# Software pipelining of the row-wise layer-norm stages (LN1, LN2 and the third norm) in the post-attention row generator

A Trainium2 kernel in raw Bass for eight cores, reviewed for correctness before it was run.

## The reference

~~~python
import numpy as np
import jax
import jax.numpy as jnp
def _softmax(x, axis=-1):
    return jax.nn.softmax(x, axis=axis)
def _gelu(x):
    return jax.nn.gelu(x, approximate=True)
def _silu(x):
    return jax.nn.silu(x)
def _sigmoid(x):
    return jax.nn.sigmoid(x)
def _layernorm(x, axis=-1, eps=1e-5):
    m = jnp.mean(x, axis=axis, keepdims=True)
    v = jnp.var(x, axis=axis, keepdims=True)
    return (x - m) / jnp.sqrt(v + eps)
def _scatter_add(tgt, idx, src, axis=0):
    return tgt.at[idx].add(src)
def _segment_sum(src, seg, n):
    return jax.ops.segment_sum(src, seg, n)
kernel_name = 'mk_macaron_d1_jaxref_1024_383fa0'
def setup_inputs(seed: int = 0):
    np.random.seed(seed)
    _w = jnp.asarray
    def _L0_attn_setup():
        import jax, jax.numpy as jnp
        import numpy as np
        D_MODEL = 1024
        H = 16
        LN_EPS = 1e-05
        def _layernorm(x, g, b):
            mu = jnp.mean(x, axis=-1, keepdims=True)
            var = jnp.mean(jnp.square(x - mu), axis=-1, keepdims=True)
            return (x - mu) * jax.lax.rsqrt(var + LN_EPS) * g + b
        def _attention(tokens, Wq, bq, Wk, bk, Wv, bv, Wo, bo, dist_scale):
            B, T, D = tokens.shape
            dh = D // H
            q = (tokens @ Wq + bq).reshape(B, T, H, dh)
            k = (tokens @ Wk + bk).reshape(B, T, H, dh)
            v = (tokens @ Wv + bv).reshape(B, T, H, dh)
            S = jnp.einsum('bthd,buhd->btuh', q, k)
            pos = jnp.arange(T)
            dist = jnp.abs(pos[None, :] - pos[:, None]).astype(S.dtype)
            S = S - dist_scale * dist[None, :, :, None]
            mask_uh = jnp.triu(jnp.ones((T, H), bool), k=1)
            S = jnp.where(mask_uh[None, None, :, :], -jnp.inf, S)
            S = S / jnp.sqrt(jnp.asarray(dh, S.dtype))
            P = jax.nn.softmax(S, axis=2)
            A = jnp.einsum('btuh,buhd->bthd', P, v).reshape(B, T, D)
            return A @ Wo + bo
        key = jax.random.key(seed)
        ks = jax.random.split(key, 16)
        B, T, D = (2, 2048, D_MODEL)
        d_ff = 4 * D
        s = 1.0 / np.sqrt(D)
        sf = 1.0 / np.sqrt(d_ff)
        return {'tokens': jax.random.normal(ks[0], (B, T, D), jnp.float32), 'Wq': jax.random.normal(ks[1], (D, D), jnp.float32) * s, 'bq': jnp.zeros((D,), jnp.float32), 'Wk': jax.random.normal(ks[2], (D, D), jnp.float32) * s, 'bk': jnp.zeros((D,), jnp.float32), 'Wv': jax.random.normal(ks[3], (D, D), jnp.float32) * s, 'bv': jnp.zeros((D,), jnp.float32), 'Wo': jax.random.normal(ks[4], (D, D), jnp.float32) * s, 'bo': jnp.zeros((D,), jnp.float32), 'dist_scale': jnp.asarray(0.01, jnp.float32), 'W1': jax.random.normal(ks[5], (D, d_ff), jnp.float32) * s, 'b1': jnp.zeros((d_ff,), jnp.float32), 'W2': jax.random.normal(ks[6], (d_ff, D), jnp.float32) * sf, 'b2': jnp.zeros((D,), jnp.float32), 'ln1_g': jnp.ones((D,), jnp.float32), 'ln1_b': jnp.zeros((D,), jnp.float32), 'ln2_g': jnp.ones((D,), jnp.float32), 'ln2_b': jnp.zeros((D,), jnp.float32)}
    _L0_attn_in = _L0_attn_setup()
    def _L0_ffn_setup():
        import jax, jax.numpy as jnp
        import numpy as np
        D_MODEL = 1024
        EXPERT_DIM = 512
        N_EXPERTS = 8
        TOP_K = 2
        def _sq_relu(h):
            return jnp.square(jax.nn.relu(h))
        key = jax.random.key(seed)
        ks = jax.random.split(key, 6)
        s = 0.02
        x = jax.random.normal(ks[0], (2, 2048, D_MODEL), dtype=jnp.float32)
        Ws1 = jax.random.normal(ks[1], (D_MODEL, EXPERT_DIM), dtype=jnp.float32) * s
        Ws2 = jax.random.normal(ks[2], (EXPERT_DIM, D_MODEL), dtype=jnp.float32) * s
        W1 = jax.random.normal(ks[3], (N_EXPERTS, D_MODEL, EXPERT_DIM), dtype=jnp.float32) * s
        W2 = jax.random.normal(ks[4], (N_EXPERTS, EXPERT_DIM, D_MODEL), dtype=jnp.float32) * s
        Wr = jax.random.normal(ks[5], (D_MODEL, N_EXPERTS), dtype=jnp.float32) * s
        return {'x': x, 'Ws1': Ws1, 'Ws2': Ws2, 'W1': W1, 'W2': W2, 'Wr': Wr}
    _L0_ffn_in = _L0_ffn_setup()
    _d = {
        "L0_attn_tokens": _L0_attn_in["tokens"],
        "L0_attn_Wq": _L0_attn_in["Wq"],
        "L0_attn_bq": _L0_attn_in["bq"],
        "L0_attn_Wk": _L0_attn_in["Wk"],
        "L0_attn_bk": _L0_attn_in["bk"],
        "L0_attn_Wv": _L0_attn_in["Wv"],
        "L0_attn_bv": _L0_attn_in["bv"],
        "L0_attn_Wo": _L0_attn_in["Wo"],
        "L0_attn_bo": _L0_attn_in["bo"],
        "L0_attn_dist_scale": _L0_attn_in["dist_scale"],
        "L0_attn_W1": _L0_attn_in["W1"],
        "L0_attn_b1": _L0_attn_in["b1"],
        "L0_attn_W2": _L0_attn_in["W2"],
        "L0_attn_b2": _L0_attn_in["b2"],
        "L0_attn_ln1_g": _L0_attn_in["ln1_g"],
        "L0_attn_ln1_b": _L0_attn_in["ln1_b"],
        "L0_attn_ln2_g": _L0_attn_in["ln2_g"],
        "L0_attn_ln2_b": _L0_attn_in["ln2_b"],
        "L0_ffn_Ws1": _L0_ffn_in["Ws1"],
        "L0_ffn_Ws2": _L0_ffn_in["Ws2"],
        "L0_ffn_W1": _L0_ffn_in["W1"],
        "L0_ffn_W2": _L0_ffn_in["W2"],
        "L0_ffn_Wr": _L0_ffn_in["Wr"],
    }
    _x0 = _d["L0_attn_tokens"]
    _d["L0_attn_tokens"] = jax.random.normal(jax.random.fold_in(jax.random.key(seed), 1), (8, 2048, 1024), dtype=_x0.dtype)
    del _x0
    return _d
def reference(L0_attn_tokens, L0_attn_Wq, L0_attn_bq, L0_attn_Wk, L0_attn_bk, L0_attn_Wv, L0_attn_bv, L0_attn_Wo, L0_attn_bo, L0_attn_dist_scale, L0_attn_W1, L0_attn_b1, L0_attn_W2, L0_attn_b2, L0_attn_ln1_g, L0_attn_ln1_b, L0_attn_ln2_g, L0_attn_ln2_b, L0_ffn_Ws1, L0_ffn_Ws2, L0_ffn_W1, L0_ffn_W2, L0_ffn_Wr):
    def _L0_attn_ref(tokens, Wq, bq, Wk, bk, Wv, bv, Wo, bo, dist_scale, W1, b1, W2, b2, ln1_g, ln1_b, ln2_g, ln2_b):
        import jax, jax.numpy as jnp
        import numpy as np
        D_MODEL = 1024
        H = 16
        LN_EPS = 1e-05
        def _layernorm(x, g, b):
            mu = jnp.mean(x, axis=-1, keepdims=True)
            var = jnp.mean(jnp.square(x - mu), axis=-1, keepdims=True)
            return (x - mu) * jax.lax.rsqrt(var + LN_EPS) * g + b
        def _attention(tokens, Wq, bq, Wk, bk, Wv, bv, Wo, bo, dist_scale):
            B, T, D = tokens.shape
            dh = D // H
            q = (tokens @ Wq + bq).reshape(B, T, H, dh)
            k = (tokens @ Wk + bk).reshape(B, T, H, dh)
            v = (tokens @ Wv + bv).reshape(B, T, H, dh)
            S = jnp.einsum('bthd,buhd->btuh', q, k)
            pos = jnp.arange(T)
            dist = jnp.abs(pos[None, :] - pos[:, None]).astype(S.dtype)
            S = S - dist_scale * dist[None, :, :, None]
            mask_uh = jnp.triu(jnp.ones((T, H), bool), k=1)
            S = jnp.where(mask_uh[None, None, :, :], -jnp.inf, S)
            S = S / jnp.sqrt(jnp.asarray(dh, S.dtype))
            P = jax.nn.softmax(S, axis=2)
            A = jnp.einsum('btuh,buhd->bthd', P, v).reshape(B, T, D)
            return A @ Wo + bo
        x_attn = _attention(tokens, Wq, bq, Wk, bk, Wv, bv, Wo, bo, dist_scale)
        x = _layernorm(tokens + x_attn, ln1_g, ln1_b)
        y = jax.nn.relu(x @ W1 + b1) @ W2 + b2
        z = _layernorm(y + x, ln2_g, ln2_b)
        return z
    def _L0_ffn_ref(x, Ws1, Ws2, W1, W2, Wr):
        import jax, jax.numpy as jnp
        import numpy as np
        D_MODEL = 1024
        EXPERT_DIM = 512
        N_EXPERTS = 8
        TOP_K = 2
        def _sq_relu(h):
            return jnp.square(jax.nn.relu(h))
        shape = x.shape
        xf = x.reshape(-1, D_MODEL)
        out_shared = _sq_relu(xf @ Ws1) @ Ws2
        logits = xf @ Wr
        top_vals, top_idx = jax.lax.top_k(logits, TOP_K)
        rw = jax.nn.softmax(top_vals.astype(jnp.float32), axis=-1).astype(x.dtype)
        onehot = jax.nn.one_hot(top_idx, N_EXPERTS, dtype=x.dtype)
        prob = jnp.einsum('tk,tke->te', rw, onehot)
        prob = jnp.trunc(prob)
        h = _sq_relu(jnp.einsum('td,edf->tef', xf, W1))
        y = jnp.einsum('tef,efd->ted', h, W2)
        out_routed = jnp.einsum('ted,te->td', y, prob)
        return (out_shared + out_routed).reshape(shape)
    x = L0_attn_tokens
    x = x + 0.5 * _L0_ffn_ref(_layernorm(x, axis=-1), L0_ffn_Ws1, L0_ffn_Ws2, L0_ffn_W1, L0_ffn_W2, L0_ffn_Wr)
    x = x + _L0_attn_ref(_layernorm(x, axis=-1), L0_attn_Wq, L0_attn_bq, L0_attn_Wk, L0_attn_bk, L0_attn_Wv, L0_attn_bv, L0_attn_Wo, L0_attn_bo, L0_attn_dist_scale, L0_attn_W1, L0_attn_b1, L0_attn_W2, L0_attn_b2, L0_attn_ln1_g, L0_attn_ln1_b, L0_attn_ln2_g, L0_attn_ln2_b)
    x = x + 0.5 * _L0_ffn_ref(_layernorm(x, axis=-1), L0_ffn_Ws1, L0_ffn_Ws2, L0_ffn_W1, L0_ffn_W2, L0_ffn_Wr)
    return x
~~~

## The kernel before

This version passed the check below.

Parts that the change does not touch are left out, as marked.

~~~python
import contextlib
import itertools
import numpy as np
import concourse.bass as bass
import concourse.mybir as mybir
from concourse.bass_utils import run_bass_kernel_spmd
F32 = mybir.dt.float32
BF16 = mybir.dt.bfloat16
I32 = mybir.dt.int32
AF = mybir.ActivationFunctionType
ALU = mybir.AluOpType
AX = mybir.AxisListType
T = 2048
D = 1024
NDC = 8
NE = 8
FE = 512
FF = 4096
NT = 16
WIDE = 3968
LN_EPS = 1e-5
VCOLS = 2048 + 15 * 1536
# ... lines 23 to 28 left out
class Seg:
    def __init__(self, tag):
        self.tag = tag
        self.steps = []
        self.ctr = {}
    def on(self, eng, fn, wait=(), inc=True):
        tok = None
        name = None
        if inc:
            name = self.tag + "_" + eng
            self.ctr[name] = self.ctr.get(name, 0) + 1
            tok = (name, self.ctr[name])
        self.steps.append((eng, fn, tuple(w for w in wait if w), (name, 1) if inc else None))
        return tok
    def dma(self, eng, sem, out, in_, wait=(), slow=False, transpose=False):
        name = self.tag + "_q" + sem
# ... lines 45 to 49 left out
        else:
            fn = lambda e: e.dma_start(out, in_, allow_slow_non_contiguous=slow)
        self.steps.append((eng, fn, tuple(w), (name, 16)))
        return (name, prev + 16)
    def all_tokens(self):
        return [(n, v) for n, v in self.ctr.items() if v > 0]
    def play(self, eng_name, eng, sems, seen):
        for (e, fn, waits, inc) in self.steps:
# ... lines 58 to 63 left out
            ins = fn(eng)
            if inc is not None:
                ins.then_inc(sems[inc[0]], inc[1])
class Kern:
    def __init__(self):
        self.nc = bass.Bass("TRN2", target_bir_lowering=False)
    def declare(self):
        nc = self.nc
        def din(name, shape, dtype=F32):
            return nc.dram_tensor(name, shape, dtype, kind="ExternalInput").ap()
        def dint(name, shape, dtype):
            return nc.dram_tensor(name, shape, dtype, kind="Internal").ap()
# ... lines 76 to 93 left out
        self.out_d = nc.dram_tensor("out", [T, D], F32, kind="ExternalOutput").ap()
# ... lines 95 to 103 left out
    def buffers(self, es):
        nc = self.nc
        sb = lambda name, shape, dtype: es.enter_context(nc.sbuf_tensor(name, shape, dtype))
# ... lines 107 to 114 left out
        self.Y = sb("Y", [128, 4 * D], F32)
        self.XT = sb("XT", [128, D], F32)
        self.SG = sb("SG", [128, 2 * D], BF16)
        self.RG = sb("RG", [128, 4 * 4096], BF16)
# ... lines 119 to 127 left out
        self.PS = es.enter_context(nc.psum_tensor("PS", [128, 4096], F32))
        sm = self.sm
        self.cst = sm[:, 0:8]
        self.cols = sm[:, 8:64]
        self.bqc = sm[:, 8:16]
        self.bkc = sm[:, 16:24]
        self.b1c = sm[:, 24:56]
        self.bvc = sm[:, 56:64]
        self.bns = [sm[:, 64:76], sm[:, 76:88]]
        self.mv1 = sm[:, 88:120]
        self.mv2 = sm[:, 120:152]
        self.rs2 = sm[:, 152:168]
        self.nm2 = sm[:, 168:184]
        self.ring6 = sm[:, 184:280]
        self.ac = sm[:, 280:281]
        self.nmb = sm[:, 281:282]
        self.flag = sm[0:1, 282:284]
        self.fm = sm[:, 284:286]
        self.ones = sm[:, 286:287]
        r = self.rt
        self.LT = r[:, 0:128]
        self.PR = r[:, 128:256]
        self.eq1 = r[:, 256:384]
        self.v1 = r[:, 384:400]
        self.v2 = r[:, 400:416]
        self.rd = r[:, 416:432]
        self.rden = r[:, 432:448]
        self.rw = r[:, 448:464]
        self.rp1 = r[:, 464:480]
    def bank(self, i):
        return self.PS[:, 512 * i:512 * (i + 1)]
    def slot(self, k):
        return self.RG[:, 4096 * (k % 4):4096 * (k % 4 + 1)]
    def xnT1(self, dc, lo, n):
        return self.KT[:, T * dc + lo:T * dc + lo + n]
    def xnT2(self, dc, lo, n):
        c = 512 * dc + lo % 512
        return self.xnT2q(lo // 512)[:, c:c + n]
    def xnT2q(self, q):
        half = self.H1[:, :] if q < 2 else self.Y[:, :].bitcast(BF16)
        return half[:, 4096 * (q % 2):4096 * (q % 2) + 4096]
    def xnT2tile(self, i):
        return self.xnT2q(i // 4).rearrange("p (c t) -> p c t", c=8)[:, :, 128 * (i % 4):128 * (i % 4) + 128]
    def small(self):
        k = self.rk % 16
        self.rk += 1
        return [self.ring6[:, 6 * k + j:6 * k + j + 1] for j in range(6)]
    def ln_stats(self, s, src, mv, wait):
        k = self.bk % 2
        self.bk += 1
        b = self.bns[k]
        s.on("vector", lambda e: e.bn_stats(b[:, 0:6], src[:, 0:512]), wait=list(wait) + [self.bns_done[k]])
        yield 0.69
        t = s.on("vector", lambda e: e.bn_stats(b[:, 6:12], src[:, 512:1024]))
        t = s.on("vector", lambda e: e.bn_aggr(mv, b[:, 0:12]), wait=[t])
        self.bns_done[k] = t
        self.t_stats = t
        yield 0.9
    def ln_rs(self, s, mv, rs, tmp, wait):
        t = s.on("scalar", lambda e: e.activation(tmp, mv[:, 1:2], AF.Ln, bias=LN_EPS, scale=1.0),
                 wait=list(wait) + [self.tok_consts])
        return s.on("scalar", lambda e: e.activation(rs, tmp, AF.Exp, bias=0.0, scale=-0.5), wait=[t])
    def ln_nm(self, s, mv, rs, nm, ng, t_rs):
        t = s.on("vector", lambda e: e.tensor_scalar_mul(ng, mv[:, 0:1], -1.0), wait=[self.t_stats])
        return s.on("scalar", lambda e: e.activation(nm, ng, AF.Identity, bias=0.0, scale=rs), wait=[t, t_rs])
    def mm(self, s, out, lhsT, rhs, first, last, wait=(), inc=False):
        return s.on("tensor", lambda e: e.matmul(out, lhsT, rhs, start=first, stop=last,
                                                 skip_group_check=True), wait=wait, inc=inc)
    def router(self, s, wait, k):
        LT3 = self.LT.rearrange("p (t e) -> p t e", e=8)
        eq3 = self.eq1.rearrange("p (t e) -> p t e", e=8)
        PR3 = self.PR.rearrange("p (t e) -> p t e", e=8)
        bc = lambda a: a.unsqueeze(2).broadcast_to([128, 16, 8])
        last = [None]
        def v(fn, w=()):
            last[0] = s.on("vector", fn, wait=[last[0]] + list(w))
            return last[0]
        v(lambda e: e.tensor_reduce(self.v1, LT3, AX.X, ALU.max), list(wait))
        v(lambda e: e.tensor_tensor(eq3, LT3, bc(self.v1), ALU.is_ge))
        v(lambda e: e.scalar_tensor_tensor(self.LT, self.eq1, -1e30, self.LT, ALU.mult, ALU.add))
        v(lambda e: e.tensor_reduce(self.v2, LT3, AX.X, ALU.max))
        t = v(lambda e: e.tensor_sub(self.rd, self.v2, self.v1))
        te = s.on("scalar", lambda e: e.activation(self.rd, self.rd, AF.Exp), wait=[t])
        v(lambda e: e.tensor_single_scalar(self.rden, self.rd, 1.0, ALU.add), [te])
        v(lambda e: e.reciprocal(self.rw, self.rden))
        v(lambda e: e.tensor_single_scalar(self.rp1, self.rw, 1.0, ALU.is_ge))
        v(lambda e: e.tensor_mul(self.rw, self.rd, self.rw))
        v(lambda e: e.tensor_single_scalar(self.rw, self.rw, 1.0, ALU.is_ge))
        v(lambda e: e.tensor_tensor(PR3, LT3, bc(self.v2), ALU.is_ge))
        v(lambda e: e.tensor_tensor(PR3, PR3, bc(self.rw), ALU.mult))
        v(lambda e: e.tensor_tensor(eq3, eq3, bc(self.rp1), ALU.mult))
        v(lambda e: e.tensor_add(self.PR, self.PR, self.eq1))
        fm = self.fm[:, k:k + 1]
        return v(lambda e: e.tensor_reduce(fm, self.PR, AX.X, ALU.max))
    def router_flag(self, s, t, bank_wait, k, ps):
        fm = self.fm[:, k:k + 1]
        tm = self.mm(s, ps[0:1, 0:1], fm, self.ones[:, 0:1], True, True,
                     wait=[t, self.tok_ones] + list(bank_wait), inc=True)
        return s.on("vector", lambda e: e.tensor_copy(self.flag[:, k:k + 1], ps[0:1, 0:1]), wait=[tm])
    def experts(self, s, xnT, rows_d, after_tile):
# ... lines 228 to 230 left out
        accs = self.VV[:, 8192:16384].bitcast(F32)
        tmp = self.VV[:, 16384:18432].bitcast(F32)
        up_last = down_last = acc = th = None
        bank_free = [None] * 8
        row_st = None
        for tb in range(4):
            for ex in range(NE):
# ... lines 238 to 240 left out
                for fc in range(4):
# ... lines 242 to 245 left out
                    hf = h[:, 512 * fc:512 * fc + 512]
                    tr = s.on("scalar", lambda e, hf=hf, ps=ps: e.activation(hf, ps, AF.Relu), wait=[up_last, down_last])
                    bank_free[fc] = tr
                    hs.append(s.on("vector", lambda e, hf=hf: e.tensor_mul(hf, hf, hf), wait=[tr]))
                k = 0
                for tt in range(4):
                    for dh in range(2):
# ... lines 253 to 261 left out
                        if ex == 0:
                            acc = s.on("vector", lambda e, dst=dst, ps=ps, col=col: e.tensor_single_scalar(
                                dst, ps, col, ALU.mult), wait=[down_last, row_st])
                        else:
                            acc = s.on("vector", lambda e, dst=dst, ps=ps, col=col: e.scalar_tensor_tensor(
                                dst, ps, col, dst, ALU.mult, ALU.add), wait=[down_last, acc])
                        bank_free[b] = acc
            for tt in range(4):
                i = 4 * tb + tt
                tl = s.dma("sync", "x", tmp, rows_d[128 * i:128 * i + 128, :], wait=[row_st, acc])
                ta = s.on("vector", lambda e, tt=tt: e.scalar_tensor_tensor(
                    tmp, accs[:, D * tt:D * tt + D], 0.5, tmp, ALU.mult, ALU.add), wait=[tl])
                row_st = s.dma("sync", "st", rows_d[128 * i:128 * i + 128, :], tmp, wait=[ta])
                if after_tile is not None:
                    row_st = after_tile(i, tmp, ta, row_st)
    def relayer(self, s):
        def tile_again(i, tmp, ta, st):
            mv = self.mv2[:, 2 * i:2 * i + 2]
            rs = self.rs2[:, i:i + 1]
            nm = self.nm2[:, i:i + 1]
            c = self.small()
            for _ in self.ln_stats(s, tmp, mv, [ta]):
                pass
            t = self.ln_rs(s, mv, rs, c[0], [self.t_stats])
            t = self.ln_nm(s, mv, rs, nm, c[1], t)
            sg = self.SG[:, 0:D]
            tx = s.on("scalar", lambda e: e.activation(sg, tmp, AF.Identity, bias=nm, scale=rs), wait=[t, st])
            return s.dma("sync", "tr", self.xnT2tile(i), sg, wait=[tx], transpose=True)
        return tile_again
    def phase_a(self, s):
        nc = self.nc
        self.bns_done = [None, None]
        self.rk = 0
        self.bk = 0
        for i, cval in enumerate([LN_EPS, -0.5, 0.125, -12.0, -1.0, 1e-30]):
# ... lines 297 to 303 left out
        x_tok = []
        def load(lo, hi, eng="sync"):
            for i in range(lo, hi):
                x_tok.append(s.dma(eng, "x%d" % i, xs[i], self.x0_d[128 * i:128 * i + 128, :]))
        sws1 = self.VV[:, 16896:20992]
        sws2 = self.VV[:, 20992:25088]
# ... lines 310 to 312 left out
        tws = s.dma("gpsimd", "ws1", as8(sws1), self.Ws1_d.rearrange("(c p) f -> p c f", p=128))
        tds = s.dma("sync", "ds", self.ac, self.ds_d.broadcast_to([128, 1]))
        tcol = s.dma("sync", "cols", self.cols, self.cols_d)
        self.tok_cols = tcol
        load(4, 16)
# ... lines 318 to 325 left out
        twd = s.dma("gpsimd", "wide", wide, self.widea_d)
        tr1a = s.dma("sync", "ra", self.XT[0:1, :], self.rows_d[1:2, :])
        tr1b = s.dma("sync", "rb", self.GC[0:1, 0:D], self.rows_d[3:4, :])
        stag = [self.SG[:, 0:D], self.SG[:, D:2 * D]] + [self.EB[:, D * k:D * k + D] for k in range(4)]
        ns = len(stag)
        stag_free = [None] * ns
        sk = [0]
        tr1 = [None] * NT
# ... lines 334 to 342 left out
        tdp = [None]
        def rows_stats(i, mv, c, wait):
            for _ in self.ln_stats(s, xs[i], mv, wait):
                pass
            return s.on("vector", lambda e: e.tensor_scalar_mul(c[1], mv[:, 0:1], -1.0), wait=[self.t_stats])
        def rows_out(i, mv, rs, nm, c, t):
            t = self.ln_rs(s, mv, rs, c[0], [t])
            t = s.on("scalar", lambda e: e.activation(nm, c[1], AF.Identity, bias=0.0, scale=rs), wait=[t])
            k = sk[0] % ns
            sk[0] += 1
            t = s.on("scalar", lambda e: e.activation(stag[k], xs[i], AF.Identity, bias=nm, scale=rs),
                     wait=[t, stag_free[k]])
            return k, t
        def stats1(i):
# ... lines 357 to 399 left out
        def relu(j):
            b, fc = j // 4, j % 4
            bk, tm = ups[j]
            hf = self.AT[:, 2048 * (b % 2) + 512 * fc:2048 * (b % 2) + 512 * fc + 512]
            tr = s.on("scalar", lambda e: e.activation(hf, self.bank(bk), AF.Relu), wait=[tm, hs_free[b % 2]])
            bank_free[bk] = tr
            ups[j] = tr
# ... lines 407 to 428 left out
        def stats2(i):
            for dh in range(2):
                bk, tm = downs[i][dh]
                xh = xs[i][:, 512 * dh:512 * dh + 512]
                t = s.on("vector", lambda e, xh=xh, ps=self.bank(bk): e.scalar_tensor_tensor(
                    xh, ps, 0.5, xh, ALU.mult, ALU.add), wait=[tm])
                bank_free[bk] = t
            c = self.small()
            half2[i] = c, rows_stats(i, self.mv2[:, 2 * i:2 * i + 2], c, [t])
            spill[i] = s.dma("sync", "sp%d" % (i % 8), self.x1_d[128 * i:128 * i + 128, :], xs[i], wait=[t])
        def apply2(i):
            c, t = half2[i]
            k, tn = rows_out(i, self.mv2[:, 2 * i:2 * i + 2], self.rs2[:, i:i + 1], self.nm2[:, i:i + 1], c, t)
            tr2[i] = stag_free[k] = s.dma("sync", "tr%d" % k, self.xnT2tile(i), stag[k],
                                          wait=[tn, tdp[0] if i >= 8 else None], transpose=True)
            x_left[i] = [tn, spill[i]]
        def value(j):
# ... lines 446 to 455 left out
        def table():
            ta = s.on("vector", lambda e: e.tensor_scalar_mul(self.ac, self.ac, -0.125), wait=[tds])
            tb = s.on("vector", lambda e: e.tensor_scalar_mul(self.nmb, self.ac, 2047.0), wait=[ta])
            tb = s.on("vector", lambda e: e.tensor_scalar(self.nmb, self.nmb, 0.0, -1.0, ALU.max, ALU.mult), wait=[tb])
            self.tok_bq = s.on("vector", lambda e: e.tensor_scalar_mul(self.bqc, self.bqc, 0.125), wait=[tcol])
            self.tok_bq = s.on("vector", lambda e: e.tensor_copy(self.wr[:, 64:72], self.bvc), wait=[tcol])
# ... lines 462 to 503 left out
        trw = s.on("vector", lambda e: e.tensor_add(self.XT[0:1, :], self.XT[0:1, :], self.GC[0:1, 0:D]),
                   wait=[tr1a, tr1b])
        self.tok_row3 = s.dma("sync", "rc", self.rowc_d, self.XT[0:1, :], wait=[trw])
        self.tok_gb = s.dma("sync", "gb", self.GB, self.rowc_d.broadcast_to([128, D]),
                            wait=[self.tok_row3] + x_left[15])
# ... lines 509 to 551 left out
    def ring_load(self, s, freed_by):
# ... lines 553 to 559 left out
        if kind is None:
            tok = s.dma("gpsimd", "rq", as8(dst), piece(self.Wq_d, 0, 1), wait=[freed_by])
        elif kind == "ga":
            tok = s.dma("sync", sem, dst.bitcast(F32).rearrange("p (r d) -> p r d", r=2),
                        src.unsqueeze(0).broadcast_to([128, 2, D]), wait=[freed_by])
        else:
            tok = s.dma("sync", sem, dst, src, wait=[freed_by, self.tok_wc[kind]])
        self.piece[name] = (k, tok)
    def fill_bank(self):
# ... lines 569 to 571 left out
    def w_piece(self, which, p):
# ... lines 573 to 576 left out
        c = 128 * (p % 4)
        return src.rearrange("p (c f) -> p c f", c=8)[:, :, c:c + 128], tok
    def proj(self, s, which, p, tq):
        w, tokw = self.w_piece(which, p)
# ... lines 581 to 589 left out
        if which == "k":
            t = s.on("scalar", lambda e: e.activation(
                self.KT[:, T * p + 512 * tq:T * p + 512 * tq + 512], ps, AF.Identity,
                bias=self.bkc[:, p:p + 1], scale=1.0), wait=[tm, self.tok_cols, self.tok_moe_pe])
            self.bank_free[bk] = t
            self.tok_k[p] = t
        elif tq == 0:
            for hh in range(2):
                lo = 64 * hh
                t = s.on("scalar", lambda e, lo=lo, hh=hh: e.activation(
                    self.q_of(p, hh)[lo:lo + 64, :], ps[lo:lo + 64, :], AF.Identity,
                    bias=self.bqc[lo:lo + 64, p:p + 1], scale=0.125),
                    wait=[tm, self.tok_bq, self.tok_qz, self.q_used.get(p - 2)])
            self.bank_free[bk] = t
            self.tok_q[(0, p)] = [t]
        else:
# ... lines 606 to 608 left out
            t = s.on("vector", lambda e: e.tensor_scalar(
                st, ps, 0.125, self.bqc[:, p:p + 1], ALU.mult, ALU.add), wait=[tm, self.tok_bq] + self.qst[k])
            self.bank_free[bk] = t
            self.qst[k] = [s.dma("sync", "qs%d" % k, self.q_d[tq, p], st, wait=[t])]
            self.tok_qd[(tq, p)] = self.qst[k][0]
        if which == "k" and tq == 3 and p == 3:
# ... lines 615 to 621 left out
    def out_row(self, s):
        tl = s.dma("sync", "ra2", self.XT[0:1, :], self.rows_d[2:3, :], wait=[self.tok_row3])
        toks = []
        for dh in range(2):
            kk, tw = self.piece[("wo", 0, dh)]
            w = self.slot(kk).rearrange("p (c f) -> p c f", c=8)
            bk = self.fill_bank()
            ps = self.bank(bk)
            for p in range(8):
                tm = self.mm(s, ps[0:1, :], self.wr[:, 64 + p:65 + p], w[:, p, :], p == 0, p == 7,
                             wait=[tw, self.bank_free[bk], self.tok_bq] if p == 0 else (), inc=p == 7)
                if p < 7:
                    yield 1
            xh = self.XT[0:1, 512 * dh:512 * dh + 512]
            t = s.on("vector", lambda e, xh=xh, ps=ps: e.tensor_add(xh, ps[0:1, :], xh), wait=[tm, tl])
            self.bank_free[bk] = t
            toks.append(t)
            yield 1
        f = self.XT[0:1, :]
        hi = [self.XT[32 * j:32 * j + 1, 0:512].bitcast(BF16) for j in range(1, 4)]
        td = []
        for j in range(3):
            t = s.on("vector", lambda e, j=j: e.tensor_copy(hi[j], f), wait=toks)
            for dh in range(2):
                td.append(s.dma("sync", "bo%d" % dh, self.bo6[3 * dh + j:3 * dh + j + 1, :],
                                hi[j][:, 512 * dh:512 * dh + 512], wait=[t]))
            if j < 2:
# ... lines 649 to 652 left out
    def proj_stream(self, s):
        for p in range(1, 8):
            for tq in range(4):
                yield from self.proj(s, "k", p, tq)
            yield from self.proj(s, "q", p, 0)
            if p == 7:
                yield from self.out_row(s)
            for tq in range(1, 4):
                yield from self.proj(s, "q", p - 1, tq)
        for tq in range(1, 4):
            yield from self.proj(s, "q", 7, tq)
        self.put("proj")
    def v_weights(self, uc, h):
        o = 256 * (h // 2) + 128 * (h % 2) if uc == 0 else vbase(uc) + 192 * (h // 2) + 64 * (h % 2)
# ... lines 667 to 669 left out
    def unit_scores(self, s, n):
# ... lines 671 to 673 left out
        for hh in range(2):
            tm = self.mm(s, po[:, 512 * hh:512 * hh + 512], self.KT[:, T * p + 128 * uc:T * p + 128 * uc + 128],
                         self.q_of(p, hh), True, True,
                         wait=self.slot_free[sl] + [self.tok_k[p]] + self.tok_q[(tb, p)] if hh == 0 else (),
                         inc=hh == 1)
        k = n % 4
        eb = self.EB[:, 1024 * k:1024 * k + 1024]
        te = s.on("scalar", lambda e: e.activation(eb, po, AF.Exp, bias=-12.0, scale=1.0),
                  wait=[tm, self.e_free[k], self.tok_consts])
        self.slot_free[sl] = [te]
        off = 1920 + 512 * tb - 128 * uc
        dp = self.DP[:, off:off + 512].unsqueeze(1).broadcast_to([128, 2, 512])
        eb3 = eb.rearrange("p (h t) -> p h t", h=2)
        self.tok_p[k] = s.on("vector", lambda e: e.tensor_tensor(eb3, eb3, dp, ALU.mult), wait=[te, self.tok_dp])
        if uc < 15:
            return
        g = 8 * tb + p
        self.q_used[g] = tm
        if 8 <= g + 2 < 32:
            tb2, p2 = (g + 2) // 8, (g + 2) % 8
            toks = []
            for hh in range(2):
                lo = 64 * hh
                toks.append(s.dma("sync", "ql%d" % hh, self.q_of(p2, hh)[lo:lo + 64, :],
                                  self.q_d[tb2, p2, lo:lo + 64, :], wait=[tm, self.tok_qd[(tb2, p2)]]))
            self.tok_q[(tb2, p2)] = toks
    def unit_pv(self, s, n):
# ... lines 701 to 712 left out
        RT = self.RT
        s.on("scalar", lambda e: e.activation(RT[0:64, :], a[64:128, :], AF.Ln, bias=1e-30, scale=1.0),
             wait=[tm, self.tok_rtfree])
        t = s.on("scalar", lambda e: e.activation(RT[64:128, :], b[0:64, :], AF.Ln, bias=1e-30, scale=1.0))
        t = s.on("scalar", lambda e: e.activation(RT[:, :], RT[:, :], AF.Exp, bias=0.0, scale=-1.0), wait=[t])
        for hh, ps in ((0, a), (1, b)):
            lo = 64 * hh
            tv = s.on("vector", lambda e, lo=lo, ps=ps: e.tensor_tensor(
                self.AT[lo:lo + 64, 512 * p:512 * p + 512], ps[lo:lo + 64, :], RT[lo:lo + 64, :], ALU.mult),
                wait=[t, self.tok_wo_last])
            self.bank_free[4 + hh] = tv
        self.tok_rtfree = tv
        if p == 7:
            self.put(("at", tb), tv)
    def put(self, key, tok=None):
        self.done[key] = (self.now, tok)
    def need(self, key, lag=0):
        while key not in self.done or self.now < self.done[key][0] + lag * self.lagging:
            yield 0
        return
    def tok(self, key):
        return self.done[key][1]
    def row_stage(self):
        k = self.stk % 2
        self.stk += 1
        return k, self.SG[:, D * k:D * k + D]
    def post_rows(self, s, b):
        if b == 0:
            yield from self.need("proj")
            self.tok_h1_free = self.tok_xn2_last
            self.ht_free = [self.tok_xn2_last]
            self.y_free = [self.tok_xn2_last] * 4
            self.stag_free = [self.qst[0] + self.qst[1], self.qst[2] + self.qst[3]]
        Y = [self.Y[:, D * k:D * k + D] for k in range(4)]
        HTt = self.HT[:, :].rearrange("p (c t) -> p c t", c=8)
        gb = self.GB
        for tt in range(4):
            i = 4 * b + tt
            if b:
                yield from self.need(("out", b - 1, tt))
            self.put(("x1", b, tt), s.dma("sync", "y%d" % tt, Y[tt], self.x1_d[128 * i:128 * i + 128, :],
                                          wait=[self.y_free[tt], self.spill[i]]))
        while ("ga", b) not in self.piece:
            yield 0
        ga = self.slot(self.piece[("ga", b)][0]).bitcast(F32)
        tga = self.piece[("ga", b)][1]
        rss = []
        for tt in range(4):
            yield from self.need(("wo", b, tt))
            c = self.small()
            k6 = (self.rk - 1) % 16
            mv = self.ring6[:, 6 * k6:6 * k6 + 2]
            rs, tmp = c[2], c[3]
            yield from self.ln_stats(s, Y[tt], mv, [self.tok(("wo", b, tt))])
            tst = self.t_stats
            trs = self.ln_rs(s, mv, rs, tmp, [tst])
            t = s.on("vector", lambda e, tt=tt, mv=mv: e.scalar_tensor_tensor(
                Y[tt], Y[tt], mv[:, 0:1], ga[:, 0:D], ALU.subtract, ALU.mult), wait=[tst, tga])
            yield 1.28
            k, sg = self.row_stage()
            t = s.on("vector", lambda e, tt=tt, rs=rs, sg=sg: e.scalar_tensor_tensor(
                sg, Y[tt], rs, ga[:, D:2 * D], ALU.mult, ALU.add), wait=[t, trs] + self.stag_free[k])
            tr = s.dma("sync", "tr%d" % k, HTt[:, :, 128 * tt:128 * tt + 128], sg,
                       wait=[t] + self.ht_free, transpose=True)
            self.stag_free[k] = [tr]
            self.put(("xt1", b, tt), tr)
            rss.append(rs)
            yield 1.28
        tga_last = t
        for tt in range(4):
            t = s.on("vector", lambda e, tt=tt: e.scalar_tensor_tensor(
                Y[tt], Y[tt], rss[tt], gb, ALU.mult, ALU.add), wait=[t, self.tok_gb])
            yield 1.28
        self.ring_load(s, tga_last)
        self.put(("fin", b), t)
        tx = self.x1_again(s, b, 0, self.tok_xt_free)
        gc = self.GC
        late = self.now + 4 * self.lagging
        for tt in range(4):
            i = 4 * b + tt
            while self.now < late:
                yield 0
            tx = s.on("vector", lambda e: e.tensor_add(self.XT[:, :], self.XT[:, :], gc[:, D:2 * D]),
                      wait=[tx, self.tok_gc])
            yield 1.22
            yield from self.need(("y", b, tt))
            c = self.small()
            k6 = (self.rk - 1) % 16
            mv = self.ring6[:, 6 * k6:6 * k6 + 2]
            rs, tmp = c[2], c[3]
            yield from self.ln_stats(s, Y[tt], mv, [self.tok(("y", b, tt))])
            trs = self.ln_rs(s, mv, rs, tmp, [self.t_stats])
            t = s.on("vector", lambda e, tt=tt, mv=mv: e.scalar_tensor_tensor(
                Y[tt], Y[tt], mv[:, 0:1], gc[:, 0:D], ALU.subtract, ALU.mult), wait=[self.t_stats, self.tok_gc])
            yield 1.28
            t = s.on("vector", lambda e, tt=tt, rs=rs: e.scalar_tensor_tensor(
                Y[tt], Y[tt], rs, self.XT[:, :], ALU.mult, ALU.add), wait=[t, trs, tx])
            yield 1.28
            if tt < 3:
                tx = self.x1_again(s, b, tt + 1, [t])
                late = self.now + 2 * self.lagging
            else:
                self.tok_xt_free = [t]
            c = self.small()
            k6 = (self.rk - 1) % 16
            mv = self.ring6[:, 6 * k6:6 * k6 + 2]
            rs, nm = c[2], c[3]
            yield from self.ln_stats(s, Y[tt], mv, [t])
            t = self.ln_rs(s, mv, rs, c[4], [self.t_stats])
            t = self.ln_nm(s, mv, rs, nm, c[5], t)
            k, sg = self.row_stage()
            t = s.on("scalar", lambda e, tt=tt, rs=rs, nm=nm, sg=sg: e.activation(
                sg, Y[tt], AF.Identity, bias=nm, scale=rs), wait=[t] + self.stag_free[k])
            tr = s.dma("sync", "tr%d" % k, HTt[:, :, 128 * tt:128 * tt + 128], sg,
                       wait=[t, self.tok_ffn1], transpose=True)
            self.stag_free[k] = [tr]
            self.put(("xn3", b, tt), tr)
    def x1_again(self, s, b, tt, wait):
        i = 4 * b + tt
        return s.dma("sync", "xt", self.XT[:, :], self.x1_d[128 * i:128 * i + 128, :], wait=wait)
    def post_fill(self, s, b):
        Y = [self.Y[:, D * k:D * k + D] for k in range(4)]
        pieces = self.piece
        yield from self.need(("at", b), 1)
        for tt in range(4):
            i = 4 * b + tt
            yield from self.need(("x1", b, tt), 3)
            for dh in range(2):
                kk, tw = pieces[("wo", b, dh)]
                bk = self.fill_bank()
                ps = self.bank(bk)
                w = as8(self.slot(kk))
                for p in range(8):
                    self.mm(s, ps, self.AT[:, 512 * p + 128 * tt:512 * p + 128 * tt + 128], w[:, p, :],
                            p == 0, False, wait=[tw, self.bank_free[bk], self.tok(("at", b))] if p == 0 else ())
                    yield 1
                tm = self.mm(s, ps, self.sel[:, 128 * dh:128 * dh + 128], self.bo6[:, :], False, True,
                             wait=self.tok_bo6 + [self.tok_sel], inc=True)
                yh = Y[tt][:, 512 * dh:512 * dh + 512]
                t = s.on("vector", lambda e, yh=yh, ps=ps, i=i: e.scalar_tensor_tensor(
                    yh, yh, self.rs2[:, i:i + 1], ps, ALU.mult, ALU.add), wait=[tm, self.tok(("x1", b, tt))])
                self.bank_free[bk] = t
                if dh == 1:
                    self.put(("wo", b, tt), t)
                yield 1
        self.tok_wo_last = tm
        self.put(("wo_all", b))
        self.ring_load(s, tm)
        self.ring_load(s, tm)
        tdown = None
        for fh in range(2):
            th = None
            order = [(fg, fc, 0, 512) for fg in range(4 * fh, 4 * fh + 4) for fc in range(4)]
            if fh == 0:
                order = [(fg, fc, lo, 256) for lo in (0, 256) for fg in (0, 1) for fc in range(4)] + order[8:]
            for fg, fc, lo, nn in order:
                if fh == 0 and fc == 0:
                    last = (lo + nn) // 128 - 1
                    yield from self.need(("xt1", b, last), 3)
                    tr = [self.tok(("xt1", b, tt)) for tt in range(last + 1)]
                kk, tw = pieces[("w1", b, fg)]
                w = as8(self.slot(kk))
                bk = self.fill_bank()
                ps = self.bank(bk)[:, 0:nn]
                for dc in range(NDC):
                    tm = self.mm(s, ps, w[:, dc, 128 * fc:128 * fc + 128], self.HT[:, 512 * dc + lo:512 * dc + lo + nn],
                                 dc == 0, dc == 7, wait=[tw, self.bank_free[bk]] + tr if dc == 0 else (), inc=dc == 7)
                    if dc < 7 and (nn == 512 or dc % 2):
                        yield 1
                g = 4 * fg + fc
                hf = self.H1[:, 512 * (g % 16) + lo:512 * (g % 16) + lo + nn]
                th = s.on("scalar", lambda e, g=g, ps=ps, hf=hf: e.activation(
                    hf, ps, AF.Relu, bias=self.b1c[:, g:g + 1], scale=1.0),
                    wait=[tm, self.tok_cols, tdown])
                self.bank_free[bk] = th
                yield 1
                if fc == 3 and lo + nn == 512:
                    yield from self.need(("fin", b))
                    self.ring_load(s, tm)
            self.tok_ffn1 = tm
            order = [(dh, tt) for dh in range(2) for tt in range(4)]
            if fh == 1:
                order = [(dh, tt) for tt in range(4) for dh in range(2)]
            for dh, tt in order:
# ... lines 897 to 909 left out
                yh = Y[tt][:, 512 * dh:512 * dh + 512]
                t = s.on("vector", lambda e, yh=yh, ps=ps: e.tensor_add(yh, ps, yh), wait=[tm, self.tok(("fin", b))])
                self.bank_free[bk] = t
                if fh == 1 and dh == 1:
                    self.put(("y", b, tt), t)
                yield 1
            tdown = tm
# ... lines 917 to 923 left out
        for lo in (0, 2):
            yield from self.need(("xn3", b, lo + 1), 3)
            tr = [self.tok(("xn3", b, tt)) for tt in range(lo + 2)]
            for fc in range(4):
                bk = self.fill_bank()
                ps = self.bank(bk)[:, 0:256]
                for dc in range(NDC):
                    c = 512 * dc + 128 * lo
                    tm = self.mm(s, ps, w1[:, dc, 128 * fc:128 * fc + 128], self.HT[:, c:c + 256],
                                 dc == 0, dc == 7, wait=[ts1, self.bank_free[bk]] + tr if dc == 0 else (), inc=dc == 7)
                    if dc < 7 and dc % 2:
                        yield 1
# ... lines 936 to 952 left out
            if lo:
                tx = s.dma("sync", "xn3", self.xn3_d.rearrange("p (c t) -> p c t", c=8)[:, :, 512 * b:512 * b + 512],
                           self.HT[:, :].rearrange("p (c t) -> p c t", c=8), wait=tr)
                self.ht_free = [tm, tx]
                if b == 3:
                    tflag = self.router(s, [tlt], 1)
            for tt in (lo, lo + 1):
                i = 4 * b + tt
                for dh in range(2):
# ... lines 962 to 970 left out
                    t = s.on("vector", lambda e, yh=yh, ps=ps: e.scalar_tensor_tensor(
                        yh, ps, 0.5, yh, ALU.mult, ALU.add), wait=[tm])
                    self.bank_free[bk] = t
                    yield 1
                self.y_free[tt] = s.dma("sync", "o%d" % tt, self.out_d[128 * i:128 * i + 128, :], Y[tt], wait=[t])
                self.put(("out", b, tt))
        if b == 3:
            bk = self.fill_bank()
# ... lines 979 to 981 left out
    def phase_b(self, s):
# ... lines 983 to 987 left out
        self.ring_next = 0
        self.now = 0
        self.lagging = 1
        self.done = {}
        self.piece = {}
        self.chunks = self.chunk_list()
        sf = self.stag_free
        self.qst = [[sf[0]], [sf[0]], [sf[1]], [sf[1]]]
        self.e_free = sf[2:6]
# ... lines 997 to 1008 left out
        n = 0
        order = [("wo%d" % dh, as8(self.wcWo[dh]), piece(self.Wo_d, 0, dh)) for dh in range(2)]
        for fh in range(2):
            order += [("w1%d" % fg, as8(self.wcW1[fg]), piece(self.W1a_d, 0, fg)) for fg in range(4 * fh, 4 * fh + 4)]
# ... lines 1013 to 1084 left out
    def build(self):
# ... lines 1086 to 1108 left out
        for seg in (A, G1, B, G2):
            for name in seg.ctr:
                sems[name] = es.enter_context(nc.semaphore(name))
# ... lines 1112 to 1130 left out
        return nc
    def branch(self, eng_name, eng, sems, seen, tok, k, before, seg):
        if seen.get(tok[0], 0) < tok[1]:
            eng.wait_ge(sems[tok[0]], tok[1])
            seen[tok[0]] = tok[1]
        val = eng.value_load(self.flag[0:1, k:k + 1].bitcast(I32))
# ... lines 1137 to 1147 left out
_WIDE_CONST = None
def _consts():
    global _WIDE_CONST
    if _WIDE_CONST is None:
        pcol = np.arange(128, dtype=np.float32)[:, None]
        j = np.arange(WIDE, dtype=np.float32)[None, :]
        _WIDE_CONST = np.abs(pcol - (j - 1920.0)).astype(np.float32)
# ... lines 1155 to 1184 left out
~~~

## The change

The row generator `post_rows` is restructured so that, in LN1 and the third norm, each tile's normalisation is split into a statistics half and an output half, with the output half issued one tile later. The ScalarE rsqrt chain then runs behind the next tile's VectorE statistics, and VectorE no longer stalls on it. Waits that later in-order VectorE tokens already imply are dropped. The last norm's output moves into a helper, `ln3_out`, and the old `late` throttle gives way to a one-step lag on `need`.

~~~diff
--- before.py
+++ after.py
@@ -171,8 +171,12 @@
     def small(self):
         k = self.rk % 16
         self.rk += 1
         return [self.ring6[:, 6 * k + j:6 * k + j + 1] for j in range(6)]
+    def small_mv(self):
+        c = self.small()
+        k = (self.rk - 1) % 16
+        return c, self.ring6[:, 6 * k:6 * k + 2]
     def ln_stats(self, s, src, mv, wait):
         k = self.bk % 2
         self.bk += 1
         b = self.bns[k]
@@ -755,79 +759,81 @@
         while ("ga", b) not in self.piece:
             yield 0
         ga = self.slot(self.piece[("ga", b)][0]).bitcast(F32)
         tga = self.piece[("ga", b)][1]
-        rss = []
-        for tt in range(4):
-            yield from self.need(("wo", b, tt))
-            c = self.small()
-            k6 = (self.rk - 1) % 16
-            mv = self.ring6[:, 6 * k6:6 * k6 + 2]
-            rs, tmp = c[2], c[3]
-            yield from self.ln_stats(s, Y[tt], mv, [self.tok(("wo", b, tt))])
-            tst = self.t_stats
-            trs = self.ln_rs(s, mv, rs, tmp, [tst])
-            t = s.on("vector", lambda e, tt=tt, mv=mv: e.scalar_tensor_tensor(
-                Y[tt], Y[tt], mv[:, 0:1], ga[:, 0:D], ALU.subtract, ALU.mult), wait=[tst, tga])
-            yield 1.28
-            k, sg = self.row_stage()
-            t = s.on("vector", lambda e, tt=tt, rs=rs, sg=sg: e.scalar_tensor_tensor(
-                sg, Y[tt], rs, ga[:, D:2 * D], ALU.mult, ALU.add), wait=[t, trs] + self.stag_free[k])
-            tr = s.dma("sync", "tr%d" % k, HTt[:, :, 128 * tt:128 * tt + 128], sg,
-                       wait=[t] + self.ht_free, transpose=True)
-            self.stag_free[k] = [tr]
-            self.put(("xt1", b, tt), tr)
-            rss.append(rs)
-            yield 1.28
-        tga_last = t
+        rss = [None] * 4
+        for tt in range(5):
+            if tt < 4:
+                yield from self.need(("wo", b, tt), 1)
+                c, mv = self.small_mv()
+                yield from self.ln_stats(s, Y[tt], mv, [self.tok(("wo", b, tt))])
+                tst = self.t_stats
+                t = s.on("vector", lambda e, tt=tt, mv=mv: e.scalar_tensor_tensor(
+                    Y[tt], Y[tt], mv[:, 0:1], ga[:, 0:D], ALU.subtract, ALU.mult), wait=[tst, tga])
+                yield 1.28
+                trs = self.ln_rs(s, mv, c[2], c[3], [tst])
+                if tt == 3:
+                    yield 0
+            if tt:
+                k, sg = self.row_stage()
+                rs, trp = rss[tt - 1]
+                tx = s.on("vector", lambda e, j=tt - 1, rs=rs, sg=sg: e.scalar_tensor_tensor(
+                    sg, Y[j], rs, ga[:, D:2 * D], ALU.mult, ALU.add), wait=[trp] + self.stag_free[k])
+                tr = s.dma("sync", "tr%d" % k, HTt[:, :, 128 * tt - 128:128 * tt], sg,
+                           wait=[tx] + self.ht_free, transpose=True)
+                self.stag_free[k] = [tr]
+                self.put(("xt1", b, tt - 1), tr)
+                yield 1.28
+            if tt < 4:
+                rss[tt] = c[2], trs
+        tga_last = tx
         for tt in range(4):
             t = s.on("vector", lambda e, tt=tt: e.scalar_tensor_tensor(
-                Y[tt], Y[tt], rss[tt], gb, ALU.mult, ALU.add), wait=[t, self.tok_gb])
+                Y[tt], Y[tt], rss[tt][0], gb, ALU.mult, ALU.add), wait=[tx, self.tok_gb])
             yield 1.28
         self.ring_load(s, tga_last)
         self.put(("fin", b), t)
         tx = self.x1_again(s, b, 0, self.tok_xt_free)
         gc = self.GC
-        late = self.now + 4 * self.lagging
-        for tt in range(4):
-            i = 4 * b + tt
-            while self.now < late:
-                yield 0
+        late = None
+        for tt in range(5):
+            if tt < 4:
+                yield from self.need(("y", b, tt), 1)
+                c, mv = self.small_mv()
+                yield from self.ln_stats(s, Y[tt], mv, [self.tok(("y", b, tt))])
+                t = s.on("vector", lambda e, tt=tt, mv=mv: e.scalar_tensor_tensor(
+                    Y[tt], Y[tt], mv[:, 0:1], gc[:, 0:D], ALU.subtract, ALU.mult), wait=[self.t_stats, self.tok_gc])
+                yield 1.28
+                trs = self.ln_rs(s, mv, c[2], c[3], [self.t_stats])
+            if late is not None:
+                self.ln3_out(s, b, HTt, *late)
+            if tt == 4:
+                break
             tx = s.on("vector", lambda e: e.tensor_add(self.XT[:, :], self.XT[:, :], gc[:, D:2 * D]),
                       wait=[tx, self.tok_gc])
             yield 1.22
-            yield from self.need(("y", b, tt))
-            c = self.small()
-            k6 = (self.rk - 1) % 16
-            mv = self.ring6[:, 6 * k6:6 * k6 + 2]
-            rs, tmp = c[2], c[3]
-            yield from self.ln_stats(s, Y[tt], mv, [self.tok(("y", b, tt))])
-            trs = self.ln_rs(s, mv, rs, tmp, [self.t_stats])
-            t = s.on("vector", lambda e, tt=tt, mv=mv: e.scalar_tensor_tensor(
-                Y[tt], Y[tt], mv[:, 0:1], gc[:, 0:D], ALU.subtract, ALU.mult), wait=[self.t_stats, self.tok_gc])
-            yield 1.28
-            t = s.on("vector", lambda e, tt=tt, rs=rs: e.scalar_tensor_tensor(
-                Y[tt], Y[tt], rs, self.XT[:, :], ALU.mult, ALU.add), wait=[t, trs, tx])
-            yield 1.28
+            t = s.on("vector", lambda e, tt=tt, rs=c[2]: e.scalar_tensor_tensor(
+                Y[tt], Y[tt], rs, self.XT[:, :], ALU.mult, ALU.add), wait=[trs, tx])
             if tt < 3:
                 tx = self.x1_again(s, b, tt + 1, [t])
-                late = self.now + 2 * self.lagging
             else:
                 self.tok_xt_free = [t]
-            c = self.small()
-            k6 = (self.rk - 1) % 16
-            mv = self.ring6[:, 6 * k6:6 * k6 + 2]
-            rs, nm = c[2], c[3]
+            yield 1.28
+            c, mv = self.small_mv()
             yield from self.ln_stats(s, Y[tt], mv, [t])
-            t = self.ln_rs(s, mv, rs, c[4], [self.t_stats])
-            t = self.ln_nm(s, mv, rs, nm, c[5], t)
-            k, sg = self.row_stage()
-            t = s.on("scalar", lambda e, tt=tt, rs=rs, nm=nm, sg=sg: e.activation(
-                sg, Y[tt], AF.Identity, bias=nm, scale=rs), wait=[t] + self.stag_free[k])
-            tr = s.dma("sync", "tr%d" % k, HTt[:, :, 128 * tt:128 * tt + 128], sg,
-                       wait=[t, self.tok_ffn1], transpose=True)
-            self.stag_free[k] = [tr]
-            self.put(("xn3", b, tt), tr)
+            t = s.on("vector", lambda e, c=c, mv=mv: e.tensor_scalar_mul(c[5], mv[:, 0:1], -1.0), wait=[self.t_stats])
+            late = tt, Y[tt], c, mv, t
+        yield 0
+    def ln3_out(self, s, b, HTt, tt, y, c, mv, t):
+        rs, nm = c[2], c[3]
+        trs = self.ln_rs(s, mv, rs, c[4], [t])
+        t = s.on("scalar", lambda e: e.activation(nm, c[5], AF.Identity, bias=0.0, scale=rs), wait=[trs])
+        k, sg = self.row_stage()
+        t = s.on("scalar", lambda e: e.activation(sg, y, AF.Identity, bias=nm, scale=rs),
+                 wait=[t] + self.stag_free[k])
+        tr = s.dma("sync", "tr%d" % k, HTt[:, :, 128 * tt:128 * tt + 128], sg, wait=[t, self.tok_ffn1], transpose=True)
+        self.stag_free[k] = [tr]
+        self.put(("xn3", b, tt), tr)
     def x1_again(self, s, b, tt, wait):
         i = 4 * b + tt
         return s.dma("sync", "xt", self.XT[:, :], self.x1_d[128 * i:128 * i + 128, :], wait=wait)
     def post_fill(self, s, b):
~~~

## The check

The check is the build for the chip, then a run in the instruction-level simulator with its race detector on. The run must end, and the outputs must be finite and agree with the reference within bounds. The ways it can end:

A. it passes
B. a data race: two accesses to the same memory (SBUF, PSUM or DRAM) that nothing orders, a PSUM bank conflict among them
C. a semaphore race: a wait that different increments can meet, or an increment or clear that is not ordered with a wait and can change what the wait sees
D. deadlock or hang: instructions wait on each other for ever, whether the build finds the cycle, the simulator stops, or the run times out
E. NaN or inf turns up in an output or on the way
F. wrong values: finite, but they differ from the reference by more than the check allows
G. a read of memory that was never written or still holds another tile's data, or an access out of bounds
H. the build refuses the kernel: no space, an operand or instruction that the hardware rules do not allow, or a check of the builder such as low-precision accumulation
I. the chip stops the program with an error

## The review, before the run

**Deadlock.** Every wait names a token returned by an earlier-emitted step, so emission order is a valid execution order and the engines cannot form a cycle. On the generator side, `post_fill` puts all four `wo` keys before it needs `xt1`, and all four `y` keys before it needs `xn3`. The five-trip loops put `xt1` and `xn3` for tiles 0 to 3, the last at `tt == 4`. The lag of 1 uses the same `lagging` mechanism that `post_fill` already uses.

**Small ring.** There are still 4 + 8 `small` calls per block over 16 slots, and column roles are unchanged: mv 0:2, rs 2, then tmp, nm and ng. A deferred `late` tuple lives for one further call. Safe.

**Closures.** The loop variables `j`, `rs`, `sg`, `c`, `mv` and `tt` are bound as defaults. `ln3_out` binds through its parameters. Safe.

**LN2 and the third norm.**
- `Y*rs + XT` waits `[trs, tx]`. `tx` is the XT add, issued on VectorE after the subtract, so its count covers that write of Y.
- `x1_again` waits for the last reader of XT.
- In `ln3_out`, Ln waits for the negated-mean token, which follows `bn_aggr` and the Y write. nm and sg then chain on ScalarE.
- The transpose waits `tok_ffn1`. `post_fill` rewrites Y only after the `xn3` tokens. Safe.

**Staging, HT, ga.** `stag_free[k]` carries the last transpose for each stage buffer. `ht_free` is set by the previous block before `wo` of this block exists. `ring_load(s, tga_last)` uses the last reader of `ga`. Safe.

**Final LN1 loop.** Each `Y*rs + gb` waits on `tx`, the fourth staging operation. That operation follows every earlier VectorE access to Y in this loop. Safe.

**LN1 output half: least trusted.** The old code read Y with `wait=[t, trs] + self.stag_free[k]`, where `t` was the subtract that wrote Y. The new code has `wait=[trp] + self.stag_free[k]`. `trp` comes from `ln_rs(..., [tst])`, which waits for the statistics and not for the subtract.

For tiles 0 to 2 something else closes the gap. The next trip's `ln_stats` makes `bn_aggr` wait for a `bn_stats` token with a higher VectorE count than the previous subtract.

Tile 3 has no next `ln_stats`. The VectorE order is:
1. `bn_aggr(3)`.
2. `t(3)` writes Y[3], waiting on `tst, tga`.
3. `tx` for Y[2], waiting on `trp(2)` and a staging DMA.
4. `tx` for Y[3], waiting on `trp(3)` and a staging DMA.

The staging DMA in step 4 carries tile 1's output, which was issued before `t(3)`. `trp(3)` proves only `tst(3)`. `if tt == 3: yield 0` changes emission timing and adds no wait.

In early blocks, interleaved attention units might happen to carry the order through PE and ScalarE. In block 3 the attention units should be finished. `post_fill` is then in the up projection, which uses PE and ScalarE and has no VectorE step before `fin`. Nothing there proves that `t(3)` has completed.

This is a same-engine read-after-write with no semaphore. The Trainium skill's VectorE page says the drain does not make such a pair safe. It also reports that one intervening VectorE operation removed the stale read on silicon, so the values would probably be right. A detector that follows semaphores would still report the pair. The existing code waits on its own engine for such dependencies throughout (`bn_aggr` on `bn_stats`, Exp on Ln, every router step), which suggests the check demands it.

**Numerics.** The arithmetic is unchanged. No PSUM use, shape or dtype changes.

Chances: A 31%, B 60%, C 1%, D 3%, E 1%, F 2%, G 1%, H 1%, I 0%.

Forecast: B

## The result

The version failed with a data race.

~~~text
RaceCondition: Single-core race (core 0)
READ(Y) without proper synchronization with prior op WRITE(Y) which is DVE instruction #442, but this READ is only synchronized with DVE instructions through #441.
Prior Instruction I-16436 : DVE TensorScalarPtr out=[dt.float32@Y_set+3072:[[4096, 128], [1, 1024]]] in=[dt.float32@Y_set+3072:[[4096, 128], [1, 1024]], dt.float32@sm_set+202:[[288, 128], [1, 1]], dt.float32@RG_set+6144:[[8192, 128], [1, 1024]]] op0=AluOpType.subtract reverse0=False op1=AluOpType.mult reverse1=False apply_transpose=False is_tensor_scalar_addr=False is_scalar_tensor_tensor=True is_tensor_tensor_scan=False negate_second_output=False  update:S[b_vector]++1
Current Instruction I-16449 : DVE TensorScalarPtr out=[dt.bfloat16@SG_set+1024:[[2048, 128], [1, 1024]]] in=[dt.float32@Y_set+3072:[[4096, 128], [1, 1024]], dt.float32@sm_set+204:[[288, 128], [1, 1]], dt.float32@RG_set+7168:[[8192, 128], [1, 1024]]] op0=AluOpType.mult reverse0=False op1=AluOpType.add reverse1=False apply_transpose=False is_tensor_scalar_addr=False is_scalar_tensor_tensor=True is_tensor_tensor_scan=False negate_second_output=False  update:S[b_vector]++1
~~~

## The repair

A later version passed the same check. Against the failing version:

~~~diff
--- before.py
+++ after.py
@@ -769,28 +769,28 @@
                 tst = self.t_stats
                 t = s.on("vector", lambda e, tt=tt, mv=mv: e.scalar_tensor_tensor(
                     Y[tt], Y[tt], mv[:, 0:1], ga[:, 0:D], ALU.subtract, ALU.mult), wait=[tst, tga])
                 yield 1.28
                 trs = self.ln_rs(s, mv, c[2], c[3], [tst])
                 if tt == 3:
                     yield 0
             if tt:
                 k, sg = self.row_stage()
-                rs, trp = rss[tt - 1]
+                rs, trp, tsub = rss[tt - 1]
                 tx = s.on("vector", lambda e, j=tt - 1, rs=rs, sg=sg: e.scalar_tensor_tensor(
-                    sg, Y[j], rs, ga[:, D:2 * D], ALU.mult, ALU.add), wait=[trp] + self.stag_free[k])
+                    sg, Y[j], rs, ga[:, D:2 * D], ALU.mult, ALU.add), wait=[trp, tsub] + self.stag_free[k])
                 tr = s.dma("sync", "tr%d" % k, HTt[:, :, 128 * tt - 128:128 * tt], sg,
                            wait=[tx] + self.ht_free, transpose=True)
                 self.stag_free[k] = [tr]
                 self.put(("xt1", b, tt - 1), tr)
                 yield 1.28
             if tt < 4:
-                rss[tt] = c[2], trs
+                rss[tt] = c[2], trs, t
         tga_last = tx
         for tt in range(4):
             t = s.on("vector", lambda e, tt=tt: e.scalar_tensor_tensor(
                 Y[tt], Y[tt], rss[tt][0], gb, ALU.mult, ALU.add), wait=[tx, self.tok_gb])
             yield 1.28
         self.ring_load(s, tga_last)
         self.put(("fin", b), t)
         tx = self.x1_again(s, b, 0, self.tok_xt_free)
         gc = self.GC
~~~

## Which parts matter

Each of these was run through the same check:

- only the part of the repair at lines 778 to 780 (from `rs, trp = rss[tt - 1]`) of the failing version: was refused by the build ("ValueError: not enough values to unpack (expected 3, got 2) /   line 1153, in build_nc: return Kern().build() /   line 1109, in build: self.phase_b(B)")
- only the part of the repair at lines 787 to 787 (from `rss[tt] = c[2], trs`) of the failing version: was refused by the build ("ValueError: too many values to unpack (expected 2) /   line 1153, in build_nc: return Kern().build() /   line 1109, in build: self.phase_b(B)")

## Why

**The fault.** In the first norm's output half, the staging step reads `Y[j]` with `wait=[trp] + self.stag_free[k]`. The version before the change had `wait=[t, trs] + self.stag_free[k]`, where `t` was the subtract that writes the same rows. The change kept the wait on the rsqrt chain and dropped the wait on the subtract. Nothing replaced it for tile 3.

**Which tile.** The message gives `Y_set+3072`, and `Y[k]` starts at `D * k` with D = 1024, so this is `Y[3]`. The prior instruction multiplies by `RG_set+6144`. In float32 terms ring slot 3 starts at 2048 * 3 = 6144, so that is `ga[:, 0:D]`, and 7168 is `ga[:, D:2 * D]`. `sm_set+202` and `sm_set+204` are columns 0 and 2 of small slot 3, because `ring6` starts at 184 and 184 + 6 * 3 = 202. These are `mv` and `rs`. The pair is the subtract of tile 3 and the staging step of tile 3.

**Why tiles 0 to 2 are ordered.**
- The subtract of tile `tt` is followed by the next trip's `ln_stats`.
- There `bn_aggr` waits for the second `bn_stats`, whose count on the VectorE semaphore is higher than the subtract's.
- The staging step of tile `tt` comes after that `bn_aggr` on the same queue, so the subtract is known to be complete.

**Why tile 3 is not.**
- In trip `tt == 3` the VectorE order is `bn_aggr`, the subtract that writes `Y[3]`, then the staging step of tile 2.
- Trip `tt == 4` runs no statistics and emits the staging step of tile 3.
- That step waits on `trp`, which is Exp after Ln after `[tst]`, and `tst` is the `bn_aggr` token taken before the subtract.
- Its other wait, `stag_free[k]`, is the transpose of tile 1's rows, because `row_stage` alternates two buffers. That transpose waits on a step of trip 2, also before the subtract.

The best-proven count is therefore one that precedes the subtract: "only synchronized with DVE instructions through #441", while the write is #442. `if tt == 3: yield 0` adds no wait.

**The repair.** `rss[tt] = c[2], trs, t` carries the subtract's token, and `wait=[trp, tsub] + self.stag_free[k]` waits on it. At that store `t` is still tile `tt`'s subtract, because the staging step assigns `tx`. The added wait is a real semaphore order, so it cures the race. For tiles 0 to 2 it repeats an order that already held. Only the `tsub` wait does the work. The three-element store and the three-name unpack bring the token there.

The runs of parts do not separate these further. Each half alone fails in Python with a tuple-length error, so they show only that the halves depend on each other. Nothing else in the change was altered, so the deferred third norm and `ln3_out` stand in the version that passed.

**Not settled.** The block is not printed. Small slot 3 fits block 0 if the ring count starts that block at a multiple of 16, but some lines that may call `small` are left out. It is also not shown whether #441 is `bn_aggr` itself or another VectorE step emitted during the `yield 0.9`.

## On a chip

The checker's objection rests on a missing semaphore order, and the Trainium skill's VectorE page says the drain between operations does not make a same-engine read after a write safe. The same page measured that one intervening VectorE operation removes the stale read, and here the staging step of tile 2 lies between the two, so wrong values on a chip are unlikely. No chip run of this kernel is shown.

## The review in hindsight

The forecast was right. The deciding step was to compare the old and new wait lists of the staging step, and then ask for each tile what else carried the dropped order. That led to "Tile 3 has no next `ln_stats`" and to "`trp(3)` proves only `tst(3)`", which is the pair the tool reported.

One supporting step was not needed. The review leaned on block 3 and allowed that in early blocks "interleaved attention units might happen to carry the order". Each `unit_scores` call issues one VectorE multiply, and 32 groups of 16 units make 512 of them before block 3's rows can be finished. The reported write is #442, so if that number counts VectorE steps of the segment, the race was found before block 3, with attention units still in the stream. On that reading the interleaving did not close the gap there.

## What to carry to other kernels

When a loop is software-pipelined, compare each consumer's wait list before and after, and for every dropped token name the wait that still implies it. Check the last trip separately: an order carried by the next trip's operations is missing where no trip follows that issues them. A token taken before an in-place write, such as a statistics token, proves nothing about that write. Program order on VectorE did not satisfy the race detector here, so a VectorE read after a VectorE write needs a wait that covers the write, its own or an earlier one on that queue, or an explicit drain between the two.
